# Moving the last unit's weights, edge sums, gamma and residual step and output normalisation from GpSimd and ScalarE to VectorE

A Trainium2 kernel in raw Bass, reviewed for correctness before it was run.

## The reference

~~~python
import numpy as np
import jax
import jax.numpy as jnp
def _softmax(x, axis=-1):
    return jax.nn.softmax(x, axis=axis)
def _gelu(x):
    return jax.nn.gelu(x, approximate=True)
def _silu(x):
    return jax.nn.silu(x)
def _sigmoid(x):
    return jax.nn.sigmoid(x)
def _layernorm(x, axis=-1, eps=1e-05):
    m = jnp.mean(x, axis=axis, keepdims=True)
    v = jnp.var(x, axis=axis, keepdims=True)
    return (x - m) / jnp.sqrt(v + eps)
def _scatter_add(tgt, idx, src, axis=0):
    return tgt.at[idx].add(src)
def _segment_sum(src, seg, n):
    return jax.ops.segment_sum(src, seg, n)
kernel_name = 'mk_adj_resnorm_d4_adj_r2_e7beaf'
def setup_inputs(seed: int=0):
    np.random.seed(seed)
    _w = jnp.asarray
    def _rec_inputs():
        import jax
        import jax.numpy as jnp
        _gk = jax.random.key(seed)
        x = -0.0005207 + 1.001 * jax.random.normal(jax.random.fold_in(_gk, 1), (64, 128, 128), jnp.float32)
        _a = jax.random.bernoulli(jax.random.fold_in(_gk, 2), 0.015625, (64, 128, 128))
        _a = jnp.logical_or(_a, jnp.swapaxes(_a, -1, -2))
        _a = jnp.logical_or(_a, jnp.eye(128, dtype=bool))
        _af = _a.astype(jnp.float32)
        adj = _af
        _nm = jnp.ones((64, 128), dtype=bool)
        nodemask = _nm
        return (x, adj, nodemask)
    x, adj, nodemask = _rec_inputs()
    def _L0_gnn_setup():
        import jax, jax.numpy as jnp
        import numpy as np
        B, N, F, H = (16, 512, 128, 128)
        key = jax.random.key(seed)
        k1, k2, k3, k4, k5 = jax.random.split(key, 5)
        x = jax.random.normal(k1, (B, N, F), dtype=jnp.float32)
        adjacency = (jax.random.uniform(k2, (B, N, N)) < 0.05).astype(jnp.float32)
        node_mask = jax.random.uniform(k3, (B, N)) < 0.9
        W1 = jax.random.normal(k4, (F, H), dtype=jnp.float32) / np.sqrt(F)
        b1 = jnp.zeros((H,), dtype=jnp.float32)
        W2 = jax.random.normal(k5, (H, F), dtype=jnp.float32) / np.sqrt(H)
        b2 = jnp.zeros((F,), dtype=jnp.float32)
        eps = jnp.zeros((1,), dtype=jnp.float32)
        return {'x': x, 'adjacency': adjacency, 'node_mask': node_mask, 'W1': W1, 'b1': b1, 'W2': W2, 'b2': b2, 'eps': eps}
    _L0_gnn_all = _L0_gnn_setup()
    _L0_gnn_in = {k: v for k, v in _L0_gnn_all.items() if k in ('W1', 'b1', 'W2', 'b2', 'eps')}
    del _L0_gnn_all
    def _L1_gnn_setup():
        import jax, jax.numpy as jnp
        import numpy as np
        key = jax.random.key(seed)
        k1, k2, k3, k4 = jax.random.split(key, 4)
        B, N, D = (8, 1024, 128)
        embeddings = jax.random.normal(k1, (B, N, D), dtype=jnp.float32)
        adjacency_matrix = jax.random.uniform(k2, (B, N, N), dtype=jnp.float32)
        cost_matrix = jax.random.uniform(k3, (B, N, N), dtype=jnp.float32)
        W = jax.random.normal(k4, (D, 2 * D), dtype=jnp.float32) * (1.0 / np.sqrt(2 * D))
        b = jnp.zeros((D,), dtype=jnp.float32)
        return {'embeddings': embeddings, 'adjacency_matrix': adjacency_matrix, 'cost_matrix': cost_matrix, 'W': W, 'b': b}
    _L1_gnn_all = _L1_gnn_setup()
    _L1_gnn_in = {k: v for k, v in _L1_gnn_all.items() if k in ('W', 'b')}
    del _L1_gnn_all
    def _L2_gnn_setup():
        import jax, jax.numpy as jnp
        import numpy as np
        def _normalize_adjacency(adj):
            N = adj.shape[-1]
            adj_self = adj + jnp.eye(N, dtype=adj.dtype)
            rowsum = adj_self.sum(axis=2)
            d_inv_sqrt = rowsum ** (-0.5)
            d_inv_sqrt = jnp.where(jnp.isinf(d_inv_sqrt), 0.0, d_inv_sqrt)
            return adj_self * d_inv_sqrt[:, :, None] * d_inv_sqrt[:, None, :]
        key = jax.random.key(seed)
        k1, k2, k3 = jax.random.split(key, 3)
        B, N, Fin, Fout = (32, 512, 128, 128)
        x = jax.random.normal(k1, (B, N, Fin), dtype=jnp.float32)
        adj = jax.random.uniform(k2, (B, N, N), dtype=jnp.float32)
        limit = float(np.sqrt(6.0 / (Fin + Fout)))
        weight = jax.random.uniform(k3, (Fin, Fout), dtype=jnp.float32, minval=-limit, maxval=limit)
        bias = jnp.zeros((Fout,), dtype=jnp.float32)
        return {'x': x, 'adj': adj, 'weight': weight, 'bias': bias}
    _L2_gnn_all = _L2_gnn_setup()
    _L2_gnn_in = {k: v for k, v in _L2_gnn_all.items() if k in ('weight', 'bias')}
    del _L2_gnn_all
    def _L3_gnn_setup():
        import jax, jax.numpy as jnp
        import numpy as np
        B, S, H, HID = (1, 512, 128, 128)
        LN_EPS = 1e-05
        def _layernorm(y, gamma, beta):
            mu = jnp.mean(y, axis=-1, keepdims=True)
            var = jnp.mean(jnp.square(y - mu), axis=-1, keepdims=True)
            return (y - mu) * jax.lax.rsqrt(var + LN_EPS) * gamma + beta
        key = jax.random.key(seed)
        ks = jax.random.split(key, 8)
        x = jax.random.normal(ks[0], (B, S, H), dtype=jnp.float32)
        adj = jax.random.uniform(ks[1], (B, S, S), dtype=jnp.float32)
        W1 = jax.random.normal(ks[2], (2 * H, HID), dtype=jnp.float32) / np.sqrt(2 * H)
        b1 = jnp.zeros((HID,), dtype=jnp.float32)
        W2 = jax.random.normal(ks[3], (HID, HID), dtype=jnp.float32) / np.sqrt(HID)
        b2 = jnp.zeros((HID,), dtype=jnp.float32)
        gamma = jnp.ones((HID,), dtype=jnp.float32)
        beta = jnp.zeros((HID,), dtype=jnp.float32)
        return {'x': x, 'adj': adj, 'W1': W1, 'b1': b1, 'W2': W2, 'b2': b2, 'gamma': gamma, 'beta': beta}
    _L3_gnn_all = _L3_gnn_setup()
    _L3_gnn_in = {k: v for k, v in _L3_gnn_all.items() if k in ('W1', 'b1', 'W2', 'b2', 'gamma', 'beta')}
    del _L3_gnn_all
    return {'x': x, 'adj': adj, 'nodemask': nodemask, 'L0_gnn_W1': _L0_gnn_in['W1'], 'L0_gnn_b1': _L0_gnn_in['b1'], 'L0_gnn_W2': _L0_gnn_in['W2'], 'L0_gnn_b2': _L0_gnn_in['b2'], 'L0_gnn_eps': _L0_gnn_in['eps'], 'L1_gnn_W': _L1_gnn_in['W'], 'L1_gnn_b': _L1_gnn_in['b'], 'L2_gnn_weight': _L2_gnn_in['weight'], 'L2_gnn_bias': _L2_gnn_in['bias'], 'L3_gnn_W1': _L3_gnn_in['W1'], 'L3_gnn_b1': _L3_gnn_in['b1'], 'L3_gnn_W2': _L3_gnn_in['W2'], 'L3_gnn_b2': _L3_gnn_in['b2'], 'L3_gnn_gamma': _L3_gnn_in['gamma'], 'L3_gnn_beta': _L3_gnn_in['beta']}
def reference(x, adj, nodemask, L0_gnn_W1, L0_gnn_b1, L0_gnn_W2, L0_gnn_b2, L0_gnn_eps, L1_gnn_W, L1_gnn_b, L2_gnn_weight, L2_gnn_bias, L3_gnn_W1, L3_gnn_b1, L3_gnn_W2, L3_gnn_b2, L3_gnn_gamma, L3_gnn_beta):
    import jax
    import jax.numpy as jnp
    def _L0_gnn_ref(x, adjacency, node_mask, W1, b1, W2, b2, eps):
        import jax, jax.numpy as jnp
        import numpy as np
        B, N, F, H = (16, 512, 128, 128)
        x_agg = jnp.einsum('bnf,bnm->bmf', x, adjacency)
        h = (1.0 + eps) * x + x_agg
        y = jnp.maximum(h @ W1 + b1, 0.0) @ W2 + b2
        return jnp.where(node_mask[..., None], y, jnp.zeros((), dtype=y.dtype))
    def _L1_gnn_ref(embeddings, adjacency_matrix, cost_matrix, W, b):
        import jax, jax.numpy as jnp
        import numpy as np
        degree = adjacency_matrix.sum(axis=-1)[:, :, None]
        sum_neighbors = jnp.einsum('bid,bij->bjd', embeddings, cost_matrix) / degree
        concatenated = jnp.concatenate([embeddings, sum_neighbors], axis=-1)
        out = jnp.einsum('bnk,dk->bnd', concatenated, W) + b
        return jax.nn.relu(out)
    def _L2_gnn_ref(x, adj, weight, bias):
        import jax, jax.numpy as jnp
        import numpy as np
        def _normalize_adjacency(adj):
            N = adj.shape[-1]
            adj_self = adj + jnp.eye(N, dtype=adj.dtype)
            rowsum = adj_self.sum(axis=2)
            d_inv_sqrt = rowsum ** (-0.5)
            d_inv_sqrt = jnp.where(jnp.isinf(d_inv_sqrt), 0.0, d_inv_sqrt)
            return adj_self * d_inv_sqrt[:, :, None] * d_inv_sqrt[:, None, :]
        adj_norm = _normalize_adjacency(adj)
        support = jnp.einsum('bni,io->bno', x, weight)
        out = jnp.einsum('bnm,bmo->bno', adj_norm, support) + bias
        return out
    def _L3_gnn_ref(x, adj, W1, b1, W2, b2, gamma, beta):
        import jax, jax.numpy as jnp
        import numpy as np
        B, S, H, HID = (1, 512, 128, 128)
        LN_EPS = 1e-05
        def _layernorm(y, gamma, beta):
            mu = jnp.mean(y, axis=-1, keepdims=True)
            var = jnp.mean(jnp.square(y - mu), axis=-1, keepdims=True)
            return (y - mu) * jax.lax.rsqrt(var + LN_EPS) * gamma + beta
        hi = jnp.einsum('bsh,hk->bsk', x, W1[:H])
        hj = jnp.einsum('bsh,hk->bsk', x, W1[H:])
        h = jax.nn.relu(hi[:, :, None, :] + hj[:, None, :, :] + b1)
        y = jnp.einsum('bijk,kl->bijl', h, W2) + b2
        y = _layernorm(y, gamma, beta)
        out = jnp.einsum('bij,bijh->bih', adj, y)
        return out
    x = _layernorm(x + _L0_gnn_ref(x, adj, nodemask, L0_gnn_W1, L0_gnn_b1, L0_gnn_W2, L0_gnn_b2, L0_gnn_eps), axis=-1)
    x = _layernorm(x + _L1_gnn_ref(x, adj, adj, L1_gnn_W, L1_gnn_b), axis=-1)
    x = _layernorm(x + _L2_gnn_ref(x, adj, L2_gnn_weight, L2_gnn_bias), axis=-1)
    x = _layernorm(x + _L3_gnn_ref(x, adj, L3_gnn_W1, L3_gnn_b1, L3_gnn_W2, L3_gnn_b2, L3_gnn_gamma, L3_gnn_beta), axis=-1)
    return x
_drawn_inputs = setup_inputs
def setup_inputs(seed=0):
    import zlib
    import numpy as np
    out = dict(_drawn_inputs(seed))
    spreads = {'L0_gnn_b1': (0.0, 0.1),
     'L0_gnn_b2': (0.0, 0.1),
     'L1_gnn_b': (0.0, 0.1),
     'L2_gnn_bias': (0.0, 0.1),
     'L3_gnn_b1': (0.0, 0.1),
     'L3_gnn_b2': (0.0, 0.1),
     'L3_gnn_gamma': (1.0, 0.2),
     'L3_gnn_beta': (0.0, 0.1)}
    factors = {}
    for name, (base, spread) in spreads.items():
        noise = np.random.default_rng([zlib.crc32(name.encode()), seed]).standard_normal(out[name].shape)
        drawn = base * np.exp(spread * noise) if base else spread * noise
        out[name] = jnp.asarray(drawn.astype(out[name].dtype))
    for name, factor in factors.items():
        out[name] = (out[name] * factor).astype(out[name].dtype)
    return out
~~~

## The kernel before

This version passed the check below.

Parts that the change does not touch are left out, as marked.

~~~python
import concourse.bass as bass
from concourse import mybir
from contextlib import ExitStack
from functools import partial
P = 128
B = 64
GROUP = 2
GROUPS = B // GROUP
SLOTS = 4
ROUNDS = GROUPS // SLOTS
PERIOD = 24.2
APART = PERIOD / SLOTS
AGES1 = 4
UNITS = GROUPS
PERIOD3 = 16.6
GW = GROUP * P
ELL = 4
CSR = 2
SLOT_W = ELL * P
CSR_W = CSR * P
CAPACITY = CSR_W
CH = 384
TILES = CH // P
ALL_CHUNKS = -(-P * P // CH)
LN_EPS = 1e-5
FRONT = ["L0_W1", "L0_W2", "L0_b2"]
BACK = ["L1_WaT", "L1_WbT", "L2_W", "L3_W1a", "L3_W1b", "L3_W2", "L1_b", "L2_b", "L3_b2", "gamma", "beta"]
COLS = ["L0_b1", "L0_eps", "L3_b1"]
FRONT_W = len(FRONT) * P + len(COLS)
BACK_W = len(BACK) * P
def gnn_stack(nc, x_d, a_d, at_d, mask_d, diag_d, front_d, back_d, a_g, at_g, out_d):
# ... lines 32 to 34 left out
    ALU = mybir.AluOpType
    ACT = mybir.ActivationFunctionType
    AX = mybir.AxisListType
    hh_s = nc.dram_tensor("hh_scratch", (GROUPS, P, GROUP * 2 * P), f32).ap()
    res_s = nc.dram_tensor("res_scratch", (GROUPS, P, GW), f32).ap()
    ot_s = nc.dram_tensor("ot_scratch", (GROUPS, P, GW), bf16).ap()
    ctx = ExitStack()
    with ctx:
        def sb(name, shape, dt=f32):
            return ctx.enter_context(nc.sbuf_tensor(name, shape, dt))
        def sem(name):
            return ctx.enter_context(nc.semaphore(name))
        front = sb("front", [P, FRONT_W])
        back = sb("back", [P, BACK_W])
        C = {n: front[:, i * P:(i + 1) * P] for i, n in enumerate(FRONT)}
# ... lines 50 to 90 left out
        X, AT = slots("X"), slots("AT")
        A = slots("A")
        A0 = slots("A0_")
        AD = slots("AD")
# ... lines 95 to 131 left out
        TE = [sb(f"TE{q}", [P, GROUP, ELL - 1, P], f32r) for q in K2]
# ... lines 133 to 135 left out
        S = [sb(f"S{q}", [P, GROUP, CSR_W], f32r) for q in K2]
        T = [sb(f"T{q}", [P, GROUP, CSR_W], f32r) for q in K2]
        ST = [sb(f"ST{q}", [P, GROUP * CSR, P]) for q in K2]
# ... lines 139 to 164 left out
        bank = [ctx.enter_context(nc.psum_tensor(f"bank{n}", [P, 512], f32)) for n in range(8)]
# ... lines 166 to 177 left out
        COUNTS = GROUP * (P + 1)
# ... lines 179 to 251 left out
        b = {n: sem("u_" + n) for n in names3}
        out_stored = [sem(f"out_stored{q}") for q in K2]
        anames = ["A_loaded", "nz_done", "counted", "cnt_ready", "off_psum", "off_ready", "in_loaded", "res_loaded", "split_up", "split_done",
                  "at_high", "at_rest", "at_middle", "at_split", "rank_done", "shifted", "pos_ready", "begun_ready", "S_psum", "S_ready",
                  "ST_psum", "ST_ready", "V_psum", "T_ready", "T16_ready", "H_psum", "hT_ready", "M_psum", "WS_ready", "Y_psum", "sq_ready",
                  "ssum_ready", "sd_ready", "rstd_done", "yn_ready", "O_psum", "acc_done", "O_ready", "gamma_done", "t_done", "stats_done",
                  "var_ready", "ostd_ready", "orstd_done", "out_ready"]
        a = {n: b[m] for n, m in zip(anames, names3)}
        a["stored"] = sem("graph_stored")
        def after(engine, name, n):
            engine.wait_ge(a[name], UNITS + n)
        SLOT_STORED = ROUNDS * 2 * 16 + 1
        def staggered(stages, r, counts, ages):
            times = [(at + APART * k, i, k) for i, (at, _) in enumerate(stages) for k in K4]
            for at, i, k in sorted((at % PERIOD, i, k) for at, i, k in times):
                age = int((stages[i][0] + APART * k) // PERIOD)
                assert age < AGES1
                if age in ages:
                    stages[i][1](k, r - age, counts[age][k])
        def count(r):
            return [SLOTS * r + k + 1 for k in K4]
        def is_last(r):
            return isinstance(r, int) and r == ROUNDS - 1
        def rounds(engine, stages, between={}, counted=()):
            def all_counts(r):
                return [count(r - age) for age in range(AGES1)]
            for r in range(AGES1):
                staggered(stages, r, all_counts(r), range(r + 1))
                if r in between:
                    between[r]()
            with engine.Fori(AGES1, ROUNDS - 1) as r:
                counts = [[engine.snap(n) for n in ns] for ns in all_counts(r)]
                for age in counted:
                    for n in counts[age]:
                        engine.wait_ge(x_loaded[0], n)
                staggered(stages, r, counts, range(AGES1))
        def wait_past(engine, semaphore, n):
            if not isinstance(n, int) or n > 0:
                engine.wait_ge(semaphore, n)
        T3 = {"idx": 0, "T": 2.44, "spu": 3.82, "hs": 6.51, "beg": 7.08, "Qp": 7.27, "rows": 8.02, "spl": 8.21, "kS": 11.23, "V": 11.89,
              "g0": 12.34, "T2": 14.04, "r0": 14.78, "cols": 15.16, "gc": 15.34, "kST": 15.55, "g1": 15.81, "rc": 16.63, "r1": 17.9,
              "m0": 18.3, "mc": 19.24, "s0": 19.26, "m1": 19.31, "sqc": 20.27, "d0": 20.97, "s1": 21.21, "dc": 21.5, "d1": 23.51,
              "std": 23.58, "rec": 24.31, "w": 25.33, "x0": 25.58, "yn": 25.84, "x1": 25.92, "a1": 28.54, "a2": 29.78, "sc": 31.11,
              "tot": 33.56, "gm": 33.91, "rs": 34.76, "st": 35.78, "ag": 37.68, "fstd": 38.76, "frec": 41.49, "om": 43.47, "sh": 46.57,
              "app": 49.01}
        AGES = 4
        START3, EARLY, CATCH, COUNTED = 216.0, 5.0, 25.0, 217.0
        def flow(stages, p, counts, ages):
            times = [(at + PERIOD3 / 2 * q, i, q) for i, (at, _) in enumerate(stages) for q in K2]
            for at, i, q in sorted((at % PERIOD3, i, q) for at, i, q in times):
                age = int((stages[i][0] + PERIOD3 / 2 * q) // PERIOD3)
                assert age < AGES
                if age in ages:
                    stages[i][1](q, 2 * (p - age) + q, lambda d=0: counts(q - 2 * age - d))
        def passage(dense, edges, once=()):
            plan = [(at, 0, i, 0, stage) for i, (at, stage) in enumerate(once)]
            for i, (at, stage) in enumerate(dense):
                for k in K4:
                    for r in range(ROUNDS):
                        if r + int((at + APART * k) // PERIOD) >= ROUNDS - 1:
                            plan.append((PERIOD * r + at + APART * k, 1, i, k, partial(stage, k, r, SLOTS * r + k + 1)))
            for i, (at, stage) in enumerate(edges):
                for q in K2:
                    for p in range(AGES):
                        if p + int((at + PERIOD3 / 2 * q) // PERIOD3) < AGES:
                            u = 2 * p + q
                            then = PERIOD3 / 2 * u + at
                            plan.append((START3 + then - EARLY * max(0.0, 1 - then / CATCH), 2, i, u, partial(stage, q, u, partial(lambda u, d=0: u + 1 - d, u))))
            for _, _, _, _, call in sorted(plan, key=lambda x: x[:4]):
                call()
        def units(engine, stages, counted=()):
            last = UNITS // 2 - 1
            def constant(p):
                return lambda d: 2 * p + 1 + d
            with engine.Fori(AGES, last) as p:
                counts = {d: engine.snap(2 * p + 1 + d) for d in range(-2 * AGES, 2)}
# ... lines 328 to 338 left out
        def _(sp):
# ... lines 340 to 371 left out
            def load_res(u, q):
                sp.dma_start(run(gRES[q][:, :, :]), res_s[bass.ds(u, 1), :, :].rearrange("o p c -> p (o c)")).then_inc(gres_loaded[q], 16)
            def first_units():
                for q in K2:
# ... lines 376 to 390 left out
            def next_res(q, u, count):
                if not isinstance(u, int) or u < UNITS - 2:
                    sp.wait_ge(b["tout_ready"], count())
                    load_res(u + 2, q)
            def store(q, u, count):
                sp.wait_ge(b["out_ready"], count())
                sp.dma_start(out_d[bass.ds(u * GROUP, GROUP), :, :].rearrange("g p f -> p g f"), y4[q][:, :, :]).then_inc(out_stored[q], 16)
            dense_stages = [(24.2, next_a), (25.28, next_x), (25.66, next_at), (26.27, keep(ot, ot_s, "ot_ready", ot_stored)),
                     (58.51, keep(res, res_s, "res_ready", stored)), (69.62, keep(hh, hh_s, "hh_ready", stored))]
# ... lines 400 to 408 left out
            with sp.If(fullest > CAPACITY):
                for q in K2:
                    sp.wait_ge(out_stored[q], UNITS // 2 * 16 + 1)
                def load_adj(g):
                    sp.dma_start(aA[:, :], a_g[bass.ds(g, 1), :, :].rearrange("o p c -> p (o c)")).then_inc(a["A_loaded"], 16)
# ... lines 414 to 418 left out
                def graph(p, h, g):
                    load_adj(g)
                    sp.dma_start(gH[0][:, h, :], hh_s[bass.ds(p, 1), :, h * 2 * P:(h + 1) * 2 * P].rearrange("o p c -> p (o c)")).then_inc(a["in_loaded"], 16)
                    sp.dma_start(aAT[:, :], at_g[bass.ds(g, 1), :, :].rearrange("o p c -> p (o c)")).then_inc(a["in_loaded"], 16)
                    sp.dma_start(gRES[0][:, h, :], res_s[bass.ds(p, 1), :, h * P:(h + 1) * P].rearrange("o p c -> p (o c)")).then_inc(a["res_loaded"], 16)
                    after(sp, "out_ready", g + 1)
                    sp.dma_start(out_d[bass.ds(g, 1), :, :].rearrange("o p c -> p (o c)"), ay4).then_inc(a["stored"], 16)
                every_graph(sp, graph)
                sp.wait_ge(a["stored"], 16 * B + 1)
            for q in K2:
                sp.wait_ge(out_stored[q], UNITS // 2 * 16 + 1)
        @block.gpsimd
        def _(pool):
# ... lines 432 to 474 left out
            def scale_adj(k, r, n):
                pool.wait_ge(s["ai_done"], n)
                pool.wait_ge(s["dis_ready"], n)
                nc.gpsimd.tensor_tensor(AD[k][:, :, :], AD[k][:, :, :], spread_cols(dis[:, k, :]), ALU.mult).then_inc(s["ad_ready"], 1)
            def mark_edges(k, r, n):
                pool.wait_ge(at_loaded[k], 16 * r + 16)
                pool.wait_ge(ot_stored[k], 16 * r + 1)
                nc.gpsimd.tensor_tensor(ot[k][:, :, :], AT[k][:, :, :], spread_rows(ident[:, :]), ALU.subtract).then_inc(s["ot_ready"], 1)
            def find_holes(k, r, n):
                pool.wait_ge(s_setp, 3)
# ... lines 485 to 489 left out
            def guard_root(k, r, n):
                pool.wait_ge(s["dis0_done"], n)
                wait_past(pool, s["t2_done"], n - SLOTS)
                nc.gpsimd.tensor_tensor(dis[:, k, :], dis0[:, k, :], hole[:, k, :], ALU.subtract).then_inc(s["dis_ready"], 1)
            def negate_mean(k, r, n):
                pool.wait_ge(s["var1"], n)
                wait_past(pool, s["shift1"], n - SLOTS)
                nc.gpsimd.tensor_tensor(mean1[k][:, :], mv[1][k][:, :, 0], minus[:, :], ALU.mult).then_inc(s["mean1"], 1)
            def make_shift(k, r, n):
                pool.wait_ge(s["mean1"], n)
                pool.wait_ge(s["rstd1"], n)
                wait_past(pool, s["x2_ready"], n - SLOTS)
                nc.gpsimd.tensor_tensor(shift1[k][:, :], mean1[k][:, :], rstd[1][k][:, :], ALU.mult).then_inc(s["shift1"], 1)
            def add_bias2(k, r, n):
                if isinstance(r, int) and r == 0:
                    pool.wait_ge(s_center, 1)
                pool.wait_ge(s["x2_ready"], n)
                wait_past(pool, s["t2_done"], n - SLOTS)
                nc.gpsimd.tensor_tensor(xb[k][:, :, :], xn[1][k][:, :, :], spread_rows(l2b[:, :]), ALU.add).then_inc(s["xb_ready"], 1)
            def residual(k, r, n):
                pool.wait_ge(s["x3_ready"], n)
                pool.wait_ge(s["sums_ready"], n)
                pool.wait_ge(stored[k], 32 * r + 1)
                nc.gpsimd.tensor_tensor(res[k][:, :, :], xn[2][k][:, :, :], bdeg[:, k, :, :], ALU.add).then_inc(s["res_ready"], 1)
            def split_lower(q, u, count):
                pool.wait_ge(gh_loaded[q], (u - q) * 8 + 16)
                pool.wait_ge(b["split_up"], count())
                wait_past(pool, b["HE1_psum"], count(2))
                wait_past(pool, b["HC_psum"], count(2))
                nc.gpsimd.tensor_tensor(run(gHl[q][:, :, :]), run(gH[q][:, :, :]), run(gHu[q][:, :, :]).bitcast(f32),
                                        ALU.subtract).then_inc(b["split_done"], 1)
            def add_ends(q, u, count):
                pool.wait_ge(gh_loaded[q], (u - q) * 8 + 16)
                wait_past(pool, b["HE1_psum"], count(2))
                nc.gpsimd.tensor_tensor(hs[q][:, :, :], gH[q][:, :, 0:P], gH[q][:, :, P:2 * P], ALU.add).then_inc(b["hs_ready"], 1)
            def add_halves(q, u, count):
                pool.wait_ge(b["ymE0_ready"], count())
                pool.wait_ge(b["ymE1_ready"], count())
                nc.gpsimd.tensor_tensor(half[:, :, :, :], ym[q][:, :, 0:2, :], ym[q][:, :, 2:4, :], ALU.add).then_inc(b["half_done"], 1)
            def add_pairs(q, u, count):
                pool.wait_ge(b["half_done"], count())
                wait_past(pool, b["tot_ready"], count(2))
                nc.gpsimd.tensor_tensor(accE[q][:, :, :], half[:, :, 0, :], half[:, :, 1, :], ALU.add).then_inc(b["accE_ready"], 1)
            def times_gamma(q, u, count):
                pool.wait_ge(b["tot_ready"], count())
                nc.gpsimd.tensor_tensor(tot[q][:, :, :], tot[q][:, :, :], spread_rows(C["gamma"]), ALU.mult).then_inc(b["gout_done"], 1)
            def add_residual(q, u, count):
                pool.wait_ge(gres_loaded[q], (u - q) * 8 + 16)
                pool.wait_ge(b["gout_done"], count())
                wait_past(pool, b["out_ready"], count(2))
                nc.gpsimd.tensor_tensor(tout[q][:, :, :], tot[q][:, :, :], gRES[q][:, :, :], ALU.add).then_inc(b["tout_ready"], 1)
            def weights(q, u, count):
                if isinstance(u, int) and u == 0:
                    pool.wait_ge(most_done, 1)
                pool.wait_ge(b["erstd_ready"], count())
                wait_past(pool, b["ymE0_ready"], count(2))
                wait_past(pool, b["ymE1_ready"], count(2))
                wait_past(pool, b["yC_ready"], count(2))
                nc.gpsimd.tensor_tensor(wE[q][:, :], erstd[q][:, :], fits[:, bass.ds(u, 1), :].rearrange("p o d -> p (o d)"), ALU.mult).then_inc(b["wE_ready"], 1)
            def out_mean(q, u, count):
                pool.wait_ge(b["omv_ready"], count())
                wait_past(pool, b["oshift_ready"], count(2))
                nc.gpsimd.tensor_tensor(omean[q][:, :], omv[q][:, :, 0], minus[:, :], ALU.mult).then_inc(b["omean_ready"], 1)
            def out_shift(q, u, count):
                pool.wait_ge(b["omean_ready"], count())
                pool.wait_ge(b["orstd_done"], count())
                wait_past(pool, b["out_ready"], count(2))
                nc.gpsimd.tensor_tensor(oshift[q][:, :], omean[q][:, :], orstd[q][:, :], ALU.mult).then_inc(b["oshift_ready"], 1)
            dense_stages = [(3.9, add_scaled), (20.34, add_identity), (20.37, mark_edges), (26.78, find_holes), (28.51, keep_counts), (33.57, negate_mean),
                     (34.21, make_shift), (34.26, guard_root), (35.9, scale_adj), (37.09, add_bias2), (48.2, residual)]
            edge_stages = [(T3["spl"], split_lower), (T3["hs"], add_ends), (T3["a1"], add_halves), (T3["a2"], add_pairs), (T3["gm"], times_gamma),
                      (T3["rs"], add_residual), (T3["w"], weights), (T3["om"], out_mean), (T3["sh"], out_shift)]
            rounds(pool, dense_stages, between={0: index_constants}, counted=(1,))
            passage(dense_stages, edge_stages)
# ... lines 564 to 566 left out
            with pool.If(fullest > CAPACITY):
                def graph(p, h, g):
                    after(pool, "in_loaded", 32 * g + 32)
                    nc.gpsimd.tensor_tensor(halves(aHu), halves(gH[0][:, h, :]), spread_rows(zeros[:, :]), ALU.add).then_inc(a["split_up"], 1)
                    after(pool, "split_up", g + 1)
                    nc.gpsimd.tensor_tensor(aHl, gH[0][:, h, :], aHu.bitcast(f32), ALU.subtract).then_inc(a["split_done"], 1)
                    nc.gpsimd.tensor_tensor(aATs[:, 0, :], aAT[:, :], zeros[:, :], ALU.add).then_inc(a["at_high"], 1)
                    after(pool, "at_high", g + 1)
                    nc.gpsimd.tensor_tensor(rest[:, :], aAT[:, :], aATs[:, 0, :], ALU.subtract).then_inc(a["at_rest"], 1)
                    after(pool, "at_rest", g + 1)
                    nc.gpsimd.tensor_tensor(aATs[:, 1, :], rest[:, :], zeros[:, :], ALU.add).then_inc(a["at_middle"], 1)
                    after(pool, "at_middle", g + 1)
                    nc.gpsimd.tensor_tensor(aATs[:, 2, :], rest[:, :], aATs[:, 1, :], ALU.subtract).then_inc(a["at_split"], 1)
                    after(pool, "O_ready", g + 1)
                    nc.gpsimd.tensor_tensor(agout, aosb, C["gamma"], ALU.mult).then_inc(a["gamma_done"], 1)
                    after(pool, "gamma_done", g + 1)
                    after(pool, "res_loaded", 16 * g + 16)
                    nc.gpsimd.tensor_tensor(atout, agout, gRES[0][:, h, :], ALU.add).then_inc(a["t_done"], 1)
                every_graph(pool, graph)
        @block.scalar
        def _(act):
# ... lines 588 to 633 left out
            def identities():
                nc.scalar.activation(ident3[:, :, :], ident[:, :].unsqueeze(1).to_broadcast([P, ELL - 1, P]), ACT.Copy).then_inc(s_ident, 1)
            keep_hT = evict(hT_ps, hT0, "hT_psum", "hT_ready")
            relu_u = evict(u_ps, rT, "u_psum", "rT_ready", ACT.Relu, bias=C["L0_b1"])
# ... lines 638 to 662 left out
            def hidden_ell(g):
                def stage(q, u, count):
                    act.wait_ge(b[f"HE{g}_psum"], count())
                    wait_past(act, b[f"YE{g}_psum"], count(1))
                    nc.scalar.activation(hE[g][:, :], HE_ps, ACT.Relu, bias=C["L3_b1"]).then_inc(b[f"hE{g}_ready"], 1)
                return stage
            def hidden_csr(q, u, count):
                act.wait_ge(b["HC_psum"], count())
                wait_past(act, b["YC_psum"], count(1))
                nc.scalar.activation(hC[:, :], run(HC_ps), ACT.Relu, bias=C["L3_b1"]).then_inc(b["hC_ready"], 1)
            def square_ell(g):
                def stage(q, u, count):
                    act.wait_ge(b[f"YE{g}_psum"], count())
                    wait_past(act, b[f"ssE{g}_ready"], count(1))
                    nc.scalar.activation(sqE[g][:, :, :], YE_ps[g], ACT.Square).then_inc(b[f"sqE{g}_ready"], 1)
                return stage
            def square_csr(q, u, count):
                act.wait_ge(b["YC_psum"], count())
                wait_past(act, b["ssC_ready"], count(1))
                nc.scalar.activation(sqC[:, :, :], YC_ps, ACT.Square).then_inc(b["sqC_ready"], 1)
            def spread(q, u, count):
                act.wait_ge(b["ssE0_ready"], count())
                act.wait_ge(b["ssE1_ready"], count())
                act.wait_ge(b["ssC_ready"], count())
                wait_past(act, b["erstd_ready"], count(2))
                nc.scalar.activation(esd[q][:, :], ssum[q][:, :], ACT.Sqrt, bias=eps_col[:, 0:1], scale=invp).then_inc(b["esd_ready"], 1)
            def out_std(q, u, count):
                act.wait_ge(b["omv_ready"], count())
                wait_past(act, b["orstd_done"], count(2))
                nc.scalar.activation(ostd[q][:, :], omv[q][:, :, 1], ACT.Sqrt, bias=eps_col[:, 0:1]).then_inc(b["ostd_ready"], 1)
            def apply_out(q, u, count):
                act.wait_ge(b["oshift_ready"], count())
                act.wait_ge(out_stored[q], (u - q) * 8 + 1)
                for g in K2:
                    last = nc.scalar.activation(y4[q][:, g, :], tout[q][:, g, :], ACT.Identity, bias=oshift[q][:, g:g + 1],
                                                scale=orstd[q][:, g:g + 1])
                last.then_inc(b["out_ready"], 1)
            dense_stages = [(6.13, keep_hT), (9.59, relu_u), (18.14, ln_std(0)), (22.88, keep_xT), (25.51, keep_sums), (26.81, keep_p), (29.16, root_rowsum),
                     (32.43, ln_std(1)), (34.71, apply1), (37.63, keep_gT), (44.5, ln_std(2)), (46.32, apply2), (51.26, keep_x3T),
                     (54.46, keep_hh)]
            edge_stages = [(T3["spu"], split_upper), (T3["Qp"], keep_Q), (T3["kS"], keep_S), (T3["kST"], keep_ST), (T3["r0"], hidden_ell(0)),
                      (T3["r1"], hidden_ell(1)), (T3["rc"], hidden_csr), (T3["s0"], square_ell(0)), (T3["s1"], square_ell(1)),
                      (T3["sqc"], square_csr), (T3["std"], spread), (T3["fstd"], out_std), (T3["app"], apply_out)]
            rounds(act, dense_stages, between={0: identities})
            passage(dense_stages, edge_stages)
            units(act, edge_stages)
            act.wait_ge(most_ready, 1)
            fullest = act.value_load(most_i[0:1, 0:1], min_val=0, max_val=P * P)
            with act.If(fullest > CAPACITY):
                def graph(p, h, g):
                    with act.Fori(0, ALL_CHUNKS) as c:
                        n = g * ALL_CHUNKS + c + 1
                        after(act, "S_psum", n)
# ... lines 716 to 728 left out
                    after(act, "var_ready", g + 1)
                    nc.scalar.activation(ostd[0][:, 0:1], omv[0][:, 0, 1:2], ACT.Sqrt, bias=eps_col[:, 0:1]).then_inc(a["ostd_ready"], 1)
                every_graph(act, graph)
        @block.vector
        def _(dve):
# ... lines 734 to 740 left out
            then(nc.vector.tensor_scalar(w2mean[:, :], C["L0_eps"], 1.0, None, ALU.add))
            nc.vector.tensor_scalar(scaled_id[:, :], ident[:, :], w2mean[:, 0:1], None, ALU.mult).then_inc(s_scaled, 1)
            def split_bias(row, bias, copies, m):
                then(nc.vector.tensor_copy(part[m][:, :], row))
# ... lines 745 to 845 left out
            def cast_counts():
# ... lines 847 to 849 left out
                nc.vector.tensor_scalar(cnt[:, :].rearrange("p (u g) -> p u g", g=GROUP), found[:, :, :], float(ELL), 0.0,
                                        ALU.subtract, ALU.max).then_inc(cnt_ready, 1)
                nc.vector.tensor_tensor(fits[:, :, 0:GROUP * ELL].rearrange("p u (g d) -> p u g d", g=GROUP),
                                        place[:, :].unsqueeze(1).unsqueeze(1).to_broadcast([P, GROUPS, GROUP, ELL]),
                                        found[:, :, :].unsqueeze(3).to_broadcast([P, GROUPS, GROUP, ELL]), ALU.is_lt)
            def fullest_graph():
                dve.wait_ge(count_psum, 1)
                nc.vector.tensor_copy(off[:, :], off_ps)
                nc.vector.tensor_scalar(off2[:, :], off_ps, 2.0, None, ALU.mult).then_inc(off_ready, 1)
                nc.vector.tensor_tensor(fits[:, :, GROUP * ELL:ROWS3].rearrange("p u (g c) -> p u g c", g=GROUP),
                                        listed[:, :].unsqueeze(1).unsqueeze(1).to_broadcast([P, GROUPS, GROUP, CSR]),
                                        graph_ps.rearrange("p (u g) -> p u g", g=GROUP).unsqueeze(3).to_broadcast([P, GROUPS, GROUP, CSR]), ALU.is_lt)
                nc.vector.tensor_reduce(most[0:1, 0:1], graph_ps[0:1, :], AX.X, ALU.max)
                nc.vector.tensor_reduce(most[0:1, 1:2], flaw_ps[0:1, :], AX.X, ALU.max).then_inc(most_done, 1)
                dve.wait_ge(most_done, 1)
                nc.vector.scalar_tensor_tensor(most[0:1, 0:1], most[0:1, 1:2], float(P * P), most[0:1, 0:1], ALU.mult, ALU.add).then_inc(most_done, 1)
                dve.wait_ge(most_done, 2)
                nc.vector.tensor_scalar(most_i[0:1, :], most[0:1, 0:1], float(P * P), 0.0, ALU.min, ALU.max).then_inc(most_ready, 1)
            def spread_last(ap, width=P):
                return ap.unsqueeze(2).to_broadcast([P, ap.shape[1], width])
            def begin(q, u, count):
                if isinstance(u, int) and u == 0:
                    dve.wait_ge(off_ready, 1)
                wait_past(dve, b["ST_psum"], count(2))
# ... lines 874 to 876 left out
            def slot_edges(q, u, count):
                dve.wait_ge(b["QT_psum"], count())
                wait_past(dve, b["HE1_psum"], count(2))
                nc.vector.tensor_tensor(TE[q][:, :, :, :], QT_ps.unsqueeze(2).to_broadcast([P, GROUP, ELL - 1, P]),
                                        odd[:, :, :].unsqueeze(1).to_broadcast([P, GROUP, ELL - 1, P]), ALU.is_equal).then_inc(b["TE_ready"], 1)
            def list_edges(q, u, count):
                dve.wait_ge(b["V_psum"], count())
                wait_past(dve, b["HC_psum"], count(2))
                nc.vector.tensor_tensor(T[q][:, :, :], SV_ps, edge7[:, :].unsqueeze(1).to_broadcast([P, GROUP, CSR_W]),
                                        ALU.is_equal).then_inc(b["T_ready"], 1)
            def sums_ell(g):
                def stage(q, u, count):
                    dve.wait_ge(b[f"sqE{g}_ready"], count())
                    wait_past(dve, b["esd_ready"], count(2))
                    nc.vector.tensor_reduce(ssum[q][:, g * ELL:(g + 1) * ELL], sqE[g][:, :, :], AX.X, ALU.add).then_inc(b[f"ssE{g}_ready"], 1)
                return stage
            def sums_csr(q, u, count):
                dve.wait_ge(b["sqC_ready"], count())
                wait_past(dve, b["esd_ready"], count(2))
                nc.vector.tensor_reduce(ssum[q][:, 2 * ELL:ROWS3], sqC[:, :, :], AX.X, ALU.add).then_inc(b["ssC_ready"], 1)
            def invert(q, u, count):
                dve.wait_ge(b["esd_ready"], count())
                wait_past(dve, b["wE_ready"], count(2))
                nc.vector.reciprocal(erstd[q][:, :], esd[q][:, :]).then_inc(b["erstd_ready"], 1)
            def weigh_ell(g):
                def stage(q, u, count):
                    dve.wait_ge(b["wE_ready"], count())
                    wait_past(dve, b["half_done"], count(2))
                    nc.vector.tensor_tensor(ym[q][:, g, :, :], YE_ps[g], spread_last(wE[q][:, g * ELL:(g + 1) * ELL]), ALU.mult).then_inc(b[f"ymE{g}_ready"], 1)
                return stage
            def weigh_csr(q, u, count):
                dve.wait_ge(b["wE_ready"], count())
                wait_past(dve, b["O_psum"], count(2))
                nc.vector.tensor_tensor(yC[q][:, :, :], YC_ps, spread_last(wE[q][:, 2 * ELL:ROWS3]), ALU.mult).then_inc(b["yC_ready"], 1)
            def total(q, u, count):
                dve.wait_ge(b["O_psum"], count())
                dve.wait_ge(b["accE_ready"], count())
                wait_past(dve, b["tout_ready"], count(2))
                nc.vector.tensor_tensor(tot[q][:, :, :], O_ps, accE[q][:, :, :], ALU.add).then_inc(b["tot_ready"], 1)
            def out_stats(q, u, count):
                dve.wait_ge(b["tout_ready"], count())
                for g in K2:
                    last = nc.vector.bn_stats(ostats[q][:, g, :], tout[q][:, g, :])
                last.then_inc(b["ostats_done"], 1)
            def out_var(q, u, count):
                dve.wait_ge(s_const, 16)
                dve.wait_ge(b["ostats_done"], count())
                wait_past(dve, b["ostd_ready"], count(2))
                wait_past(dve, b["omean_ready"], count(2))
                for g in K2:
                    last = nc.vector.bn_aggr(omv[q][:, g, :], ostats[q][:, g, :])
                last.then_inc(b["omv_ready"], 1)
            def out_rstd(q, u, count):
                dve.wait_ge(b["ostd_ready"], count())
                wait_past(dve, b["out_ready"], count(2))
                nc.vector.reciprocal(orstd[q][:, :], ostd[q][:, :]).then_inc(b["orstd_done"], 1)
            dense_stages = [(5.48, find_flaws), (14.94, sum0), (15.62, stats0), (16.57, var0), (19.4, rstd0), (20.43, apply0), (26.49, degrees), (27.21, sum1a),
                     (28.48, sum1b), (30.57, stats1), (31.6, inverse_root), (31.93, var1), (32.89, rstd1), (39.51, sum2),
                     (41.27, stats2), (42.85, var2), (44.78, rstd2)]
            edge_stages = [(T3["beg"], begin), (T3["T"], slot_edges), (T3["T2"], list_edges), (T3["d0"], sums_ell(0)), (T3["d1"], sums_ell(1)), (T3["dc"], sums_csr),
                      (T3["rec"], invert), (T3["x0"], weigh_ell(0)), (T3["x1"], weigh_ell(1)), (T3["yn"], weigh_csr),
                      (T3["tot"], total), (T3["st"], out_stats), (T3["ag"], out_var), (T3["frec"], out_rstd)]
            rounds(dve, dense_stages, between={1: center_layer3, 2: split_layer3, 3: edge_tables}, counted=(1, 2, 3))
            passage(dense_stages, edge_stages, once=[(COUNTED, cast_counts), (COUNTED + 1.2, fullest_graph)])
            units(dve, edge_stages, counted=range(-8, 1))
            dve.wait_ge(most_ready, 1)
            fullest = dve.value_load(most_i[0:1, 0:1], min_val=0, max_val=P * P)
            with dve.If(fullest > CAPACITY):
                nc.vector.tensor_scalar(edge1[:, :], edge[:, :], 1.0, None, ALU.add)
                def mark(n):
                    after(dve, "A_loaded", 16 * n)
                    nc.vector.tensor_scalar(nz[:, :], aA[:, :], 0.0, None, ALU.not_equal).then_inc(a["nz_done"], 1)
                    after(dve, "nz_done", n)
                with dve.Fori(0, B) as g:
                    mark(g + 1)
                    nc.vector.tensor_reduce(cntf[:, bass.ds(g, 1)], nz[:, :], AX.X, ALU.add).then_inc(a["counted"], 1)
                after(dve, "counted", B)
                nc.vector.tensor_copy(cnt[:, :], cntf[:, :]).then_inc(a["cnt_ready"], 1)
# ... lines 955 to 957 left out
                def graph(p, h, g):
# ... lines 959 to 962 left out
                    after(dve, "rank_done", g + 1)
                    nc.vector.scalar_tensor_tensor(pos32[:, :], rank[:, :], goff[:, 0:1], nz[:, :], ALU.add, ALU.mult).then_inc(a["shifted"], 1)
                    with dve.Fori(0, ALL_CHUNKS) as c:
                        n = g * ALL_CHUNKS + c + 1
# ... lines 967 to 974 left out
                        after(dve, "ST_ready", n)
                        nc.vector.tensor_tensor(aWS, aM_ps, aST, ALU.mult).then_inc(a["WS_ready"], 1)
                        after(dve, "sq_ready", n)
                        nc.vector.tensor_reduce(assum, asq, AX.X, ALU.add).then_inc(a["ssum_ready"], 1)
# ... lines 979 to 981 left out
                        nc.vector.tensor_scalar(pos32[:, :], pos32[:, :], float(CH), None, ALU.subtract)
                        nc.vector.tensor_scalar(goff[:, :], goff[:, :], float(CH), None, ALU.subtract).then_inc(a["shifted"], 1)
                        after(dve, "O_psum", n)
                        nc.vector.tensor_tensor(acc[:, :], acc[:, :], aO_ps, ALU.add).then_inc(a["acc_done"], 1)
# ... lines 986 to 990 left out
                    after(dve, "stats_done", g + 1)
                    nc.vector.bn_aggr(omv[0][:, 0, :], ostats[0][:, 0, :]).then_inc(a["var_ready"], 1)
                    after(dve, "ostd_ready", g + 1)
                    nc.vector.reciprocal(orstd[0][:, 0:1], ostd[0][:, 0:1]).then_inc(a["orstd_done"], 1)
                    after(dve, "orstd_done", g + 1)
                    dve.wait_ge(a["stored"], 16 * g + 1)
                    nc.vector.tensor_scalar(ay4, atout, omv[0][:, 0, 0:1], orstd[0][:, 0:1], ALU.subtract, ALU.mult).then_inc(a["out_ready"], 1)
                every_graph(dve, graph)
        @block.tensor
        def _(pe):
# ... lines 1001 to 1145 left out
            def mlp_csr(q, u, count):
                if isinstance(u, int) and u == 0:
                    pe.wait_ge(s["t2_done"], GROUPS)
                pe.wait_ge(b["hC_ready"], count())
                wait_past(pe, b["yC_ready"], count(1))
                project(YC_ps, hC, GROUP * CSR, "YC_psum")
            def scatter(q, u, count):
                if isinstance(u, int) and u == 0:
                    pe.wait_ge(s["hh_ready"], GROUPS)
                pe.wait_ge(b["yC_ready"], count())
                pe.wait_ge(b["ST_ready"], count())
                wait_past(pe, b["tot_ready"], count(1))
                for g in K2:
                    for c in range(CSR):
# ... lines 1160 to 1210 left out
def kernel(x, adj, nodemask, L0_gnn_W1, L0_gnn_b1, L0_gnn_W2, L0_gnn_b2, L0_gnn_eps, L1_gnn_W, L1_gnn_b,
# ... lines 1212 to 1237 left out
    ap = {n: nc.dram_tensor(n, a.shape, mybir.dt.from_np(a.dtype), kind="ExternalInput").ap() for n, a in arrays.items()}
    out = nc.dram_tensor("out", (B, P, P), mybir.dt.float32, kind="ExternalOutput").ap()
# ... lines 1240 to 1244 left out
~~~

## The change

The last unit of the edge phase has no later unit to overlap with, so each hop between engines adds to the kernel's tail. For `u == UNITS - 1` the GpSimd stages `weights`, `add_halves`, `add_pairs`, `times_gamma` and `add_residual`, and the ScalarE stage `apply_out`, return without emitting anything. VectorE does the same work inside `invert`, `total` and `out_rstd`. It increments the same semaphores once each, so every total still reaches `UNITS` and the consumers need no change.

~~~diff
--- before.py
+++ after.py
@@ -295,8 +295,10 @@
               "tot": 33.56, "gm": 33.91, "rs": 34.76, "st": 35.78, "ag": 37.68, "fstd": 38.76, "frec": 41.49, "om": 43.47, "sh": 46.57,
               "app": 49.01}
         AGES = 4
         START3, EARLY, CATCH, COUNTED = 216.0, 5.0, 25.0, 217.0
+        def at_end(u):
+            return isinstance(u, int) and u == UNITS - 1
         def flow(stages, p, counts, ages):
             times = [(at + PERIOD3 / 2 * q, i, q) for i, (at, _) in enumerate(stages) for q in K2]
             for at, i, q in sorted((at % PERIOD3, i, q) for at, i, q in times):
                 age = int((stages[i][0] + PERIOD3 / 2 * q) // PERIOD3)
@@ -522,24 +524,34 @@
                 pool.wait_ge(gh_loaded[q], (u - q) * 8 + 16)
                 wait_past(pool, b["HE1_psum"], count(2))
                 nc.gpsimd.tensor_tensor(hs[q][:, :, :], gH[q][:, :, 0:P], gH[q][:, :, P:2 * P], ALU.add).then_inc(b["hs_ready"], 1)
             def add_halves(q, u, count):
+                if at_end(u):
+                    return
                 pool.wait_ge(b["ymE0_ready"], count())
                 pool.wait_ge(b["ymE1_ready"], count())
                 nc.gpsimd.tensor_tensor(half[:, :, :, :], ym[q][:, :, 0:2, :], ym[q][:, :, 2:4, :], ALU.add).then_inc(b["half_done"], 1)
             def add_pairs(q, u, count):
+                if at_end(u):
+                    return
                 pool.wait_ge(b["half_done"], count())
                 wait_past(pool, b["tot_ready"], count(2))
                 nc.gpsimd.tensor_tensor(accE[q][:, :, :], half[:, :, 0, :], half[:, :, 1, :], ALU.add).then_inc(b["accE_ready"], 1)
             def times_gamma(q, u, count):
+                if at_end(u):
+                    return
                 pool.wait_ge(b["tot_ready"], count())
                 nc.gpsimd.tensor_tensor(tot[q][:, :, :], tot[q][:, :, :], spread_rows(C["gamma"]), ALU.mult).then_inc(b["gout_done"], 1)
             def add_residual(q, u, count):
+                if at_end(u):
+                    return
                 pool.wait_ge(gres_loaded[q], (u - q) * 8 + 16)
                 pool.wait_ge(b["gout_done"], count())
                 wait_past(pool, b["out_ready"], count(2))
                 nc.gpsimd.tensor_tensor(tout[q][:, :, :], tot[q][:, :, :], gRES[q][:, :, :], ALU.add).then_inc(b["tout_ready"], 1)
             def weights(q, u, count):
+                if at_end(u):
+                    return
                 if isinstance(u, int) and u == 0:
                     pool.wait_ge(most_done, 1)
                 pool.wait_ge(b["erstd_ready"], count())
                 wait_past(pool, b["ymE0_ready"], count(2))
@@ -690,8 +702,10 @@
                 act.wait_ge(b["omv_ready"], count())
                 wait_past(act, b["orstd_done"], count(2))
                 nc.scalar.activation(ostd[q][:, :], omv[q][:, :, 1], ACT.Sqrt, bias=eps_col[:, 0:1]).then_inc(b["ostd_ready"], 1)
             def apply_out(q, u, count):
+                if at_end(u):
+                    return
                 act.wait_ge(b["oshift_ready"], count())
                 act.wait_ge(out_stored[q], (u - q) * 8 + 1)
                 for g in K2:
                     last = nc.scalar.activation(y4[q][:, g, :], tout[q][:, g, :], ACT.Identity, bias=oshift[q][:, g:g + 1],
@@ -897,8 +911,12 @@
             def invert(q, u, count):
                 dve.wait_ge(b["esd_ready"], count())
                 wait_past(dve, b["wE_ready"], count(2))
                 nc.vector.reciprocal(erstd[q][:, :], esd[q][:, :]).then_inc(b["erstd_ready"], 1)
+                if at_end(u):
+                    dve.wait_ge(b["erstd_ready"], count())
+                    wait_past(dve, b["yC_ready"], count(2))
+                    nc.vector.tensor_tensor(wE[q][:, :], erstd[q][:, :], fits[:, u, :], ALU.mult).then_inc(b["wE_ready"], 1)
             def weigh_ell(g):
                 def stage(q, u, count):
                     dve.wait_ge(b["wE_ready"], count())
                     wait_past(dve, b["half_done"], count(2))
@@ -907,13 +925,31 @@
             def weigh_csr(q, u, count):
                 dve.wait_ge(b["wE_ready"], count())
                 wait_past(dve, b["O_psum"], count(2))
                 nc.vector.tensor_tensor(yC[q][:, :, :], YC_ps, spread_last(wE[q][:, 2 * ELL:ROWS3]), ALU.mult).then_inc(b["yC_ready"], 1)
+            def last_ends(q, u, count):
+                dve.wait_ge(b["ymE0_ready"], count())
+                dve.wait_ge(b["ymE1_ready"], count())
+                dve.wait_ge(b["accE_ready"], count(1))
+                nc.vector.tensor_tensor(half[:, :, :, :], ym[q][:, :, 0:2, :], ym[q][:, :, 2:4, :], ALU.add).then_inc(b["half_done"], 1)
+                dve.wait_ge(b["half_done"], count())
+                nc.vector.tensor_tensor(accE[q][:, :, :], half[:, :, 0, :], half[:, :, 1, :], ALU.add).then_inc(b["accE_ready"], 1)
+            def last_sums(q, u, count):
+                dve.wait_ge(b["tot_ready"], count())
+                nc.vector.tensor_tensor(tot[q][:, :, :], tot[q][:, :, :], C["gamma"].unsqueeze(1).to_broadcast([P, GROUP, P]), ALU.mult).then_inc(b["gout_done"], 1)
+                dve.wait_ge(b["gout_done"], count())
+                dve.wait_ge(gres_loaded[q], (u - q) * 8 + 16)
+                dve.wait_ge(b["out_ready"], count(2))
+                nc.vector.tensor_tensor(tout[q][:, :, :], tot[q][:, :, :], gRES[q][:, :, :], ALU.add).then_inc(b["tout_ready"], 1)
             def total(q, u, count):
+                if at_end(u):
+                    last_ends(q, u, count)
                 dve.wait_ge(b["O_psum"], count())
                 dve.wait_ge(b["accE_ready"], count())
                 wait_past(dve, b["tout_ready"], count(2))
                 nc.vector.tensor_tensor(tot[q][:, :, :], O_ps, accE[q][:, :, :], ALU.add).then_inc(b["tot_ready"], 1)
+                if at_end(u):
+                    last_sums(q, u, count)
             def out_stats(q, u, count):
                 dve.wait_ge(b["tout_ready"], count())
                 for g in K2:
                     last = nc.vector.bn_stats(ostats[q][:, g, :], tout[q][:, g, :])
@@ -929,8 +965,14 @@
             def out_rstd(q, u, count):
                 dve.wait_ge(b["ostd_ready"], count())
                 wait_past(dve, b["out_ready"], count(2))
                 nc.vector.reciprocal(orstd[q][:, :], ostd[q][:, :]).then_inc(b["orstd_done"], 1)
+                if at_end(u):
+                    dve.wait_ge(b["orstd_done"], count())
+                    dve.wait_ge(out_stored[q], (u - q) * 8 + 1)
+                    for g in K2:
+                        last = nc.vector.tensor_scalar(y4[q][:, g, :], tout[q][:, g, :], omv[q][:, g, 0:1], orstd[q][:, g:g + 1], ALU.subtract, ALU.mult)
+                    last.then_inc(b["out_ready"], 1)
             dense_stages = [(5.48, find_flaws), (14.94, sum0), (15.62, stats0), (16.57, var0), (19.4, rstd0), (20.43, apply0), (26.49, degrees), (27.21, sum1a),
                      (28.48, sum1b), (30.57, stats1), (31.6, inverse_root), (31.93, var1), (32.89, rstd1), (39.51, sum2),
                      (41.27, stats2), (42.85, var2), (44.78, rstd2)]
             edge_stages = [(T3["beg"], begin), (T3["T"], slot_edges), (T3["T2"], list_edges), (T3["d0"], sums_ell(0)), (T3["d1"], sums_ell(1)), (T3["dc"], sums_csr),
~~~

## The check

The check is the build for the chip, then a run in the instruction-level simulator with its race detector on. The run must end, and the outputs must be finite and agree with the reference within bounds. The ways it can end:

A. it passes
B. a data race: two accesses to the same memory (SBUF, PSUM or DRAM) that nothing orders, a PSUM bank conflict among them
C. a semaphore race: a wait that different increments can meet, or an increment or clear that is not ordered with a wait and can change what the wait sees
D. deadlock or hang: instructions wait on each other for ever, whether the build finds the cycle, the simulator stops, or the run times out
E. NaN or inf turns up in an output or on the way
F. wrong values: finite, but they differ from the reference by more than the check allows
G. a read of memory that was never written or still holds another tile's data, or an access out of bounds
H. the build refuses the kernel: no space, an operand or instruction that the hardware rules do not allow, or a check of the builder such as low-precision accumulation
I. the chip stops the program with an error

## The review, before the run

**When `at_end` fires.** `units` loops over `Fori(AGES, last)` with `last = 15`, so loop trips reach at most u = 29. Unit 31 (q = 1) belongs to the tail after the loop. `next_res` already tests `isinstance(u, int)`, so u should be a Python int there. Each of `wE_ready`, `half_done`, `accE_ready`, `gout_done`, `tout_ready` and `out_ready` gets 31 increments from its old engine and one from VectorE, 32 in all.

Every one of these semaphores now has two incrementing engines. Each needs the old engine's 31st increment ordered before VectorE's.

**Tail order.** Times are measured from the start of unit 30; unit 31 adds 8.3.
- VectorE: x0₃₀ 25.58, rec₃₁ 32.61, tot₃₀ 33.56, x0₃₁ 33.88, st₃₀ 35.78, ag₃₀ 37.68, frec₃₀ 41.49, tot₃₁ 41.86, st₃₁ 44.08, ag₃₁ 45.98, frec₃₁ 49.79.
- ScalarE: app₂₉ 40.71, fstd₃₁ 47.06, app₃₀ 49.01.

**Semaphores that are ordered.**
- `wE_ready`: x0₃₀ waits for 31 before rec₃₁.
- `half_done` and `accE_ready`: `last_ends` waits `accE_ready` at `count(1)` = 31, and GpSimd's `add_pairs` had waited for `half_done` 31.
- `gout_done` and `tout_ready`: st₃₀ waits for `tout_ready` 31 before tot₃₁, and `add_residual` had waited for `gout_done` 31.

**`out_ready` deserves the least trust.** ScalarE's 31st increment is `apply_out` for u = 30. VectorE's own increment is in `out_rstd` for u = 31. Before it VectorE waits for:
- `ostd_ready` 32, from fstd₃₁, which ScalarE issues before app₃₀;
- `out_ready` at `count(2)` = 30, which is unit 29;
- `orstd_done` 32, its own increment;
- `out_stored[1]` ≥ 30·8+1 = 241, the store of unit 29.

None of these implies that `apply_out` for unit 30 has finished. SP's `store` for unit 30 waits `out_ready` ≥ 31. That value can be 30 ScalarE increments plus VectorE's one, with `y4[0]` still being written.

The window is realistic. Both sides start from fstd₃₁. ScalarE then runs two `[128,128]` activations with pointer bias and scale, and the Trainium skill's page "ScalarE: Activation LUTs" puts such instructions at a few hundred ns each. VectorE runs a small reciprocal and two cheap `tensor_scalar` instructions, provided the unit 29 store has landed. VectorE may well increment first. A wait on `out_ready` at `count(1)` before the final write would close it; no such line exists.

**Buffers.**
- `half` is single: the `accE_ready` 31 wait covers GpSimd's last read.
- `wE[1]`: yn comes before x1, so `yC_ready` 30 alone does not cover `weigh_ell(1)` of unit 29. `total` for unit 29 waited `accE_ready` 30, which follows `ymE1_ready` 30, so it is covered.
- `accE[1]`: its last reader is `total` for unit 29. st₂₉ waited `tout_ready` 30, which follows it.
- `tot[1]`: the in-place update is guarded by `tot_ready` 32 and `gout_done` 32.
- `tout[1]`: ScalarE's unit 29 read is covered by `out_ready` 30.
- `gRES[1]`: needs 256; sixteen loads of 16 give 256.
- `y4[1]`: covered by `out_stored[1]` 241.
- `omv[1]`: its same-engine read is ordered through `ostd_ready` 32, which waited `omv_ready` 32. `erstd` and `orstd` have explicit waits.
- `fits`: VectorE waited on `most_done` after writing it.

**Deadlock.** At tot₃₁ VectorE needs app₂₉, sh₂₉ and the unit 30 pair sum. None of them depends on later VectorE work. GpSimd still runs `out_mean` and `out_shift` for unit 31; their result is unused but their waits are met.

**Shapes and numerics.** `fits[:, u, :]` is 12 wide, like `wE`. `half` has three free dimensions, as `slot_edges` already uses on VectorE. (tout − mean)·rstd equals the old shift form up to rounding. No PSUM operand is new.

A 13%, B 13%, C 66%, D 3%, E 1%, F 2%, G 1%, H 1%, I 0%

Forecast: C

## The result

The version failed with a semaphore race.

~~~text
SemaphoreRace: SP (I-750) waits for semaphore $242 u_out_ready >= 31, which can be met by Activation (I-3721) (incremented it to 31) and also by DVE (I-5949) (incremented it to 32): on hardware the wait may pass after either.
~~~

## The repair

A later version passed the same check. Against the failing version:

~~~diff
--- before.py
+++ after.py
@@ -909,18 +909,19 @@
                 wait_past(dve, b["esd_ready"], count(2))
                 nc.vector.tensor_reduce(ssum[q][:, 2 * ELL:ROWS3], sqC[:, :, :], AX.X, ALU.add).then_inc(b["ssC_ready"], 1)
             def invert(q, u, count):
                 dve.wait_ge(b["esd_ready"], count())
                 wait_past(dve, b["wE_ready"], count(2))
                 nc.vector.reciprocal(erstd[q][:, :], esd[q][:, :]).then_inc(b["erstd_ready"], 1)
                 if at_end(u):
                     dve.wait_ge(b["erstd_ready"], count())
                     wait_past(dve, b["yC_ready"], count(2))
+                    dve.wait_ge(b["wE_ready"], count(1))
                     nc.vector.tensor_tensor(wE[q][:, :], erstd[q][:, :], fits[:, u, :], ALU.mult).then_inc(b["wE_ready"], 1)
             def weigh_ell(g):
                 def stage(q, u, count):
                     dve.wait_ge(b["wE_ready"], count())
                     wait_past(dve, b["half_done"], count(2))
                     nc.vector.tensor_tensor(ym[q][:, g, :, :], YE_ps[g], spread_last(wE[q][:, g * ELL:(g + 1) * ELL]), ALU.mult).then_inc(b[f"ymE{g}_ready"], 1)
                 return stage
             def weigh_csr(q, u, count):
                 dve.wait_ge(b["wE_ready"], count())
@@ -929,18 +930,19 @@
             def last_ends(q, u, count):
                 dve.wait_ge(b["ymE0_ready"], count())
                 dve.wait_ge(b["ymE1_ready"], count())
                 dve.wait_ge(b["accE_ready"], count(1))
                 nc.vector.tensor_tensor(half[:, :, :, :], ym[q][:, :, 0:2, :], ym[q][:, :, 2:4, :], ALU.add).then_inc(b["half_done"], 1)
                 dve.wait_ge(b["half_done"], count())
                 nc.vector.tensor_tensor(accE[q][:, :, :], half[:, :, 0, :], half[:, :, 1, :], ALU.add).then_inc(b["accE_ready"], 1)
             def last_sums(q, u, count):
                 dve.wait_ge(b["tot_ready"], count())
+                dve.wait_ge(b["tout_ready"], count(1))
                 nc.vector.tensor_tensor(tot[q][:, :, :], tot[q][:, :, :], C["gamma"].unsqueeze(1).to_broadcast([P, GROUP, P]), ALU.mult).then_inc(b["gout_done"], 1)
                 dve.wait_ge(b["gout_done"], count())
                 dve.wait_ge(gres_loaded[q], (u - q) * 8 + 16)
                 dve.wait_ge(b["out_ready"], count(2))
                 nc.vector.tensor_tensor(tout[q][:, :, :], tot[q][:, :, :], gRES[q][:, :, :], ALU.add).then_inc(b["tout_ready"], 1)
             def total(q, u, count):
                 if at_end(u):
                     last_ends(q, u, count)
                 dve.wait_ge(b["O_psum"], count())
@@ -963,18 +965,19 @@
                     last = nc.vector.bn_aggr(omv[q][:, g, :], ostats[q][:, g, :])
                 last.then_inc(b["omv_ready"], 1)
             def out_rstd(q, u, count):
                 dve.wait_ge(b["ostd_ready"], count())
                 wait_past(dve, b["out_ready"], count(2))
                 nc.vector.reciprocal(orstd[q][:, :], ostd[q][:, :]).then_inc(b["orstd_done"], 1)
                 if at_end(u):
                     dve.wait_ge(b["orstd_done"], count())
                     dve.wait_ge(out_stored[q], (u - q) * 8 + 1)
+                    dve.wait_ge(b["out_ready"], count(1))
                     for g in K2:
                         last = nc.vector.tensor_scalar(y4[q][:, g, :], tout[q][:, g, :], omv[q][:, g, 0:1], orstd[q][:, g:g + 1], ALU.subtract, ALU.mult)
                     last.then_inc(b["out_ready"], 1)
             dense_stages = [(5.48, find_flaws), (14.94, sum0), (15.62, stats0), (16.57, var0), (19.4, rstd0), (20.43, apply0), (26.49, degrees), (27.21, sum1a),
                      (28.48, sum1b), (30.57, stats1), (31.6, inverse_root), (31.93, var1), (32.89, rstd1), (39.51, sum2),
                      (41.27, stats2), (42.85, var2), (44.78, rstd2)]
             edge_stages = [(T3["beg"], begin), (T3["T"], slot_edges), (T3["T2"], list_edges), (T3["d0"], sums_ell(0)), (T3["d1"], sums_ell(1)), (T3["dc"], sums_csr),
                       (T3["rec"], invert), (T3["x0"], weigh_ell(0)), (T3["x1"], weigh_ell(1)), (T3["yn"], weigh_csr),
                       (T3["tot"], total), (T3["st"], out_stats), (T3["ag"], out_var), (T3["frec"], out_rstd)]
~~~

## Which parts matter

Each of these was run through the same check:

- only the part of the repair at lines 918 to 918 (from `nc.vector.tensor_tensor(wE[q][:, :], erstd[q][:, :], fits[:, u, :], AL`) of the failing version: failed with a semaphore race, as before
- only the part of the repair at lines 938 to 938 (from `nc.vector.tensor_tensor(tot[q][:, :, :], tot[q][:, :, :], C["gamma"].u`) of the failing version: failed with a semaphore race, as before
- only the part of the repair at lines 972 to 972 (from `for g in K2:`) of the failing version: passed the check

## Why

**The fault.** The change gives `u_out_ready` a second incrementing engine. ScalarE's `apply_out` still does units 0 to 30, one increment each, so its 31st increment is unit 30's. VectorE does unit 31 inside `out_rstd`, on the second pass of the new `for g in K2:` loop, through `last.then_inc(b["out_ready"], 1)`. Nothing orders these two increments.

SP's `store` waits `sp.wait_ge(b["out_ready"], count())`. With `count()` equal to u + 1, the wait for 31 belongs to unit 30. That wait is meant to say that ScalarE has finished `y4[0]`.

**The waits that VectorE passes first.** In `out_rstd` for unit 31, before its increment, VectorE waits for four things.
- `ostd_ready` 32, which ScalarE's `out_std` for unit 31 gives. By the stage times that stage stands at 38.76 + 8.3 = 47.06, ahead of `apply_out` for unit 30 at 49.01. It says nothing about `apply_out` for unit 30.
- `out_ready` at `count(2)`, which is 30, so only unit 29 is covered.
- `orstd_done` 32, which is VectorE's own increment.
- `out_stored[1]` at 30·8 + 1 = 241, which is the store of unit 29.

All four can be met with `out_ready` still at 30. VectorE's increment could then make it 31, and SP could store unit 30 before ScalarE had written it.

In the simulated run ScalarE came first ("incremented it to 31") and VectorE second ("incremented it to 32"). The checker objects because, with no order between the two, either may satisfy the wait for 31.

**The repair.** The line that removes the fault is `dve.wait_ge(b["out_ready"], count(1))` before the final loop over `y4`. For unit 31, `count(1)` is 31, and VectorE has not yet incremented. The value can then only be 31 ScalarE increments, so unit 30's `apply_out` must be complete before VectorE adds the 32nd.

SP's wait for 31 is met by ScalarE alone, and its wait for 32 by VectorE alone. This is a cure: it supplies the missing order. It does not close a cycle, because `apply_out` for unit 30 needs nothing that VectorE does later. That line alone passed the check.

**The other two lines.** The runs with only the added `wE_ready` wait, and with only the added `tout_ready` wait, failed as before. Since the third line passes without them, this fault does not need them. The code shows why.
- `weigh_ell` for unit 30 already waits for `wE_ready` 31. At 25.58 it precedes `invert` for unit 31 at 32.61 on the same engine.
- `out_stats` for unit 30 already waits for `tout_ready` 31. At 35.78 it precedes `total` for unit 31 at 41.86.

They restate an existing order at the place that relies on it.

**Not settled.** The tool stopped at the race, so no run shows a wrong output. How often VectorE would come first on a chip is not shown. The loop tail that emits units 30 and 31 is left out above; the order used here comes from the stage times, and the runs agree with it.

## On a chip

The fault could do harm on a chip: if VectorE's increment came first, SP's DMA for unit 30 could read `y4[0]` while ScalarE was still writing it, and graphs 60 and 61 could get old or mixed rows with no error. This rests on the code and on the Trainium skill's page "Trainium Architecture — The Big Picture", which says that engines run in parallel and synchronize only through semaphores. No chip run is shown.

## The review in hindsight

The forecast was right, and the review named the semaphore, the two increments and the waiter that the tool later reported. The deciding step was listing the waits that VectorE passes in `out_rstd` before its own increment, then finding "None of these implies that `apply_out` for unit 30 has finished." It also named the cure, a wait on `out_ready` at `count(1)` before the final write, which passed alone.

It cleared `wE_ready` and `tout_ready` by finding an earlier VectorE wait for 31, and the partial runs agree: the extra waits there were not needed.

One part was weaker. "VectorE may well increment first" was a timing estimate, and in the simulated run ScalarE came first. The verdict did not depend on it: the check objected to the missing order although ScalarE came first.

## What to carry to other kernels

When the last trip's work moves to another engine but keeps the same counting semaphore, the semaphore has two incrementing engines. Matching totals are not enough where a wait asks for the old engine's last count: the new engine must know that the old engine's last increment has happened before it adds its own. For each such semaphore, look for a wait on the new engine that implies the previous count. A wait two counts back, as is usual for double buffers, by itself leaves the increment in between free to come later.
